# A change to a kernel

A Trainium2 kernel in raw Bass. Each change is traced through the code before it is run; then its result is given, and at the end why.

## The inputs

From the reference program:

~~~python
kernel_name = 'mk_vit_tower_d2_tok_img1024_r4_7f2948'
~~~

The reference program's inputs, by name, type and shape:

~~~text
x: float32 [8, 3, 256, 256]
L0_tok_scharr: float32 [2, 1, 3, 3]
L0_attn_w_qkv: float32 [256, 768]
L0_attn_b_qkv: float32 [768]
L0_attn_w_proj: float32 [256, 256]
L0_attn_b_proj: float32 [256]
L0_ffn_weight: float32 [256, 256]
L1_attn_W_qkv: float32 [768, 256]
L1_attn_b_qkv: float32 [768]
L1_attn_W_proj: float32 [256, 256]
L1_attn_b_proj: float32 [256]
L1_attn_proj_mat: float32 [64, 16]
L1_ffn_clip_x: float32 [1]
L1_ffn_clip_down: float32 [1]
L1_ffn_w_gate: float32 [704, 256]
L1_ffn_w_up: float32 [704, 256]
L1_ffn_w_down: float32 [256, 704]
~~~

## The kernel

This version passes the check below. Parts that the changes do not touch are left out, as marked.

~~~python
from contextlib import ExitStack
import concourse.bass as bass
from concourse import mybir
F32 = mybir.dt.float32
BF16 = mybir.dt.bfloat16
ALU = mybir.AluOpType
ACT = mybir.ActivationFunctionType
AX = mybir.AxisListType
RMAX = bass.bass_isa.ReduceOp.max
RADD = bass.bass_isa.ReduceOp.add
P = 128
IMG, CH, S, D = 8, 3, 256, 256
T = S // P
# ... lines 14 to 19 left out
MC = (HID + P - 1) // P
# ... lines 21 to 25 left out
GROUPS = 8
# ... lines 27 to 29 left out
GRAY = (0.2989, 0.587, 0.114)
# ... lines 31 to 42 left out
def later(b):
    return not (isinstance(b, int) and b == 0)
def present(i):
    return {k: not isinstance(i, int) or 0 <= i + k < IMG for k in range(-5, 6)}
def run_steps(engine, step, behind, ahead):
    for i in range(-ahead, behind + 1):
        step(i)
    with engine.Fori(behind + 1, IMG - ahead) as i:
        step(i)
    for i in range(IMG - ahead, IMG + behind):
        step(i)
def first(b):
    return isinstance(b, int) and b == 0
# ... lines 56 to 68 left out
def build(nc, x, scharr, w0, b0, wp0, bp0, wt, w1, b1, wp1, bp1, pm, clip_x, clip_d, wg, wu, wd, out):
    with ExitStack() as ctx:
# ... lines 71 to 81 left out
        scale = [sb(f"ffn_scale{i}", [P, MC]) for i in range(2)]
# ... lines 83 to 85 left out
        per_image_layers(nc, x, scharr, w0, b0, wp0, bp0, wt, w1, b1, wp1, bp1, pm, clip_x, clip_d, wg, wu, wd,
                         hall, xall, ident, identb, ones, small, stat, wT, wdT, scale, dcols, sig, xmaxs)
        gated_feed_forward(nc, hall, xall, ident, identb, small, stat, wT, wdT, scale, dcols, sig, xmaxs, out)
def per_image_layers(nc, x, scharr, w0, b0, wp0, bp0, wt, w1, b1, wp1, bp1, pm, clip_x, clip_d, wg, wu, wd,
                     hall, xall, ident, identb, ones, small, stat, wT, wdT, scale, dcols, sig, xmaxs):
    with ExitStack() as ctx:
# ... lines 92 to 95 left out
        def sem(name):
            return ctx.enter_context(nc.semaphore(name))
# ... lines 98 to 113 left out
        xin = sb("xin", [P, CH * T, D])
        gpad = sb("gpad", [P, T, D + 2])
# ... lines 116 to 119 left out
        h = [sb(f"h{i}", [P, T, D]) for i in range(3)]
        hb = [sb(f"hb{i}", [P, T, D]) for i in range(2)]
        bst = [sb(f"bst{i}", [P, T, 6]) for i in range(4)]
        mv = [sb(f"mv{i}", [P, T, 2]) for i in range(4)]
        vare = [sb(f"vare{i}", [P, T]) for i in range(4)]
        rstd = [sb(f"rstd{i}", [P, T]) for i in range(4)]
        fence = sb("fence", [P, 8])
        xn = [sb("xn_tokens", [P, T, D]), *[sb("xn", [P, T, D])] * 2]
        xt = sb("xt", [P, KC, S])
        qkf = [sb(f"qkf{i}", [P, 4, S]) for i in range(2)]
        parts = [sb(f"parts{i}", [P, PARTS, 4, S], BF16) for i in range(2)]
        qs0 = sb("qs0", [AUG, NH, S], BF16)
        ks0 = sb("ks0", [AUG, NH, S], BF16)
        qks1 = sb("qks1", [AUG, NH // 2, 2, 2, S], BF16)
        va = [sb(f"va{i}", [P, T, NH, VW]) for i in range(2)]
        negm = [sb(f"negm{i}", [P, T, NH]) for i in range(2)]
        negk = sb("negk", [P, T, NH])
        mres = [sb(f"mres{i}", [P, T, NH]) for i in range(2)]
        mpart = [sb(f"mpart{i}", [P, T, P // NH, NH], BF16) for i in range(2)]
        mt = [sb(f"mt{i}", [PARTS * NH, S], BF16) for i in range(2)]
        pt = sb("pt", [P, 4, 2, T, S])
        kp = sb("kp", [P, T, NH * NF])
        qp = sb("qp", [P, NH // 2, S])
        kvt = sb("kvt", [P, D])
        kvd = sb("kvd", [P, NH // 2, 2, VW])
        outt = sb("outt", [P, SLOTS * S])
# ... lines 146 to 152 stand in the diff
        qpb = qp[:].rearrange("p q s -> p (q s)").bitcast(BF16)
        wn = [ptf[:, i * MC * D:(i + 1) * MC * D].rearrange("p (m d) -> p m d", d=D) for i in range(2)]
        wdn = kpf[:, 0:KC * HID].rearrange("p (c n) -> p c n", c=KC)
        wq = [qpb[:, i * MC * D:(i + 1) * MC * D].rearrange("p (m d) -> p m d", d=D) for i in range(2)]
        wdq = outt[:].bitcast(BF16)[:, 0:KC * HID].rearrange("p (c n) -> p c n", c=KC)
        diag = kpf[:, KC * HID:KC * HID + KC * P].rearrange("p (c n) -> p c n", c=KC)
        winv = sb("ffn_winv", [P, 2 * MC + KC])
        dscale = sb("ffn_dscale", [P, KC])
        clip = sb("ffn_clip", [P, 2])
        w_rows = [P] * (MC - 1) + [HLAST]
        score = [psum(f"score{i}", [P, 2, 512]) for i in range(2)]
        heads_out = psum("heads_out", [P, 2, 512])
        bank = [psum(f"bank{i}", [P, 512]) for i in range(2)]
        o_slots = heads_out[:, :, :].rearrange("p a (b s) -> p (a b) s", b=2)
        o_view = heads_out[:, :, :].rearrange("p t (n e) -> p t n e", e=VW)
        score_b = [k[:, :, :].bitcast(BF16) for k in score]
        heads_b = heads_out[:, :, :].bitcast(BF16)
        places = [bank[0][:, :], bank[1][:, :], score[0], score[1], heads_out]
        def place(name):
            return places[PLACE[name]]
        max_ps = [(heads_out[:, 0, :] if PLACE[n] == 4 else place(n)).bitcast(BF16) for n in ("max0", "max1")]
        taps_in = sem("taps_in")
        qkv_in = sems("qkv_in", 2)
        square_in = sems("square_in", 2)
        misc_in = sem("misc_in")
        taps_zeros = sem("taps_zeros")
        row_zeros = sem("row_zeros")
        rows_in = sem("rows_in")
        diagonal_set = sem("diagonal_set")
        pad_zeros = sem("pad_zeros")
        consts = sem("consts")
        bands = sem("bands")
        ones_rows = sem("ones_rows")
        bias_scaled = sem("bias_scaled")
        tern_sum = sem("tern_sum")
        tern_mean = sem("tern_mean")
        tern_set = sem("tern_set")
        pm_split = sem("pm_split")
        pms_in = sem("pms_in")
        w8_in = sems("w8_in", 3)
        w8_rows = sem("w8_rows")
        w8_scaled = sems("w8_scaled", 3)
        w8_round = sems("w8_round", 3)
        w8_diag = sem("w8_diag")
        w8_ps = sem("w8_ps")
        w8_done = sem("w8_done")
        clip_exp = sem("clip_exp")
# ... lines 200 to 206 stand in the diff
        conv_ps = sem("conv_ps")
        edge_abs = sem("edge_abs")
        h0_done = sem("h0_done")
        stats = sems("stats", 4)
        aggr = sems("aggr", 4)
        rstd_done = sems("rstd_done", 4)
        ln_done = sems("ln_done", 4)
        xt_ps = sems("xt_ps", 3)
        xt_done = sems("xt_done", 3)
        qkv_ps = sems("qkv_ps", 2)
        qk_f32 = sems("qk_f32", 2)
        high = sems("high", 2)
        rest = sems("rest", 2)
        v_done = sems("v_done", 2)
        stack_in = sems("stack_in", 2)
        s_ps = sem("s_ps")
        smax = sems("smax", 2)
        msplit = sems("msplit", 2)
        mt_ps = sems("mt_ps", 2)
        mt_done = sems("mt_done", 2)
        mrow_in = sems("mrow_in", 2)
        st_ps = sem("st_ps")
        exp_done = sem("exp_done")
        pv_done = sem("pv_done")
        outt_done = sems("outt_done", 2)
        outb_ps = sems("outb_ps", 2)
# ... lines 233 to 257 left out
        def _(sp):
# ... lines 259 to 262 left out
            def load_x(b):
                if later(b):
                    sp.wait_ge(gray_done, b * 2)
                sp.dma_start(xin[:], x[b].rearrange("c (t p) w -> p (c t) w", p=P)).then_inc(x_in, 16)
            def write_padded(b):
                sp.wait_ge(gray_done, b * 2 + 2)
                sp.dma_start(padded[1:S + 1].rearrange("(t p) c -> p t c", p=P), gpad[:]).then_inc(padded_out, 16)
            def read_columns(b):
                sp.wait_ge(padded_out, b * 16 + 16)
                if first(b):
# ... lines 273 to 343 left out
            def step(i):
# ... lines 345 to 350 left out
                if here[3]:
                    write_padded(i + 3)
                    if first(i + 3):
# ... lines 354 to 359 left out
                if here[2]:
                    for pi in range(PARTS):
                        stack_part(i + 2, 0, pi)
                    if first(i + 2):
                        stack_projection()
                if here[3] and here[4] and not first(i + 3):
# ... lines 366 to 368 left out
            run_steps(nc.sync, step, 0, 4)
        @block.gpsimd
        def _(pool):
# ... lines 372 to 375 left out
            g.memset(gpad[:], 0.0).then_inc(pad_zeros, 1)
# ... lines 377 to 385 left out
                               (small[:, 2:4], -0.5), (small[:, 4:5], FEAT_EPS), (small[:, 5:6], ROUND),
                               (small[:, 6:7], -ROUND), (ones[:], 1.0),
                               (kvd[:], 0.0), (va[0][:, :, :, HD + 1:VW], 0.0), (va[1][:, :, :, HD + 1:VW], 0.0),
                               (va[0][:, :, :, HD:HD + 1], 1.0), (va[1][:, :, :, HD:HD + 1], 1.0),
                               (mpart[0][:], 0.0), (mpart[1][:], 0.0)):
                g.memset(dst, value).then_inc(consts, 1)
            pool.wait_ge(consts, N_CONST - 2)
            g.affine_select(out=ident[:], in_=ident[:], compare_op=ALU.not_equal, fill=1.0, base=0,
                            pattern=[[-1, P]], channel_multiplier=1).then_inc(consts, 1)
            pool.wait_ge(consts, N_CONST - 1)
            g.tensor_copy(identb[:], ident[:]).then_inc(consts, 1)
            pool.wait_ge(consts, N_CONST)
            g.memset(ks0[STACK:AUG], 1.0).then_inc(ones_rows, 1)
            pool.wait_ge(ones_rows, 1)
            g.memset(pms[STACK:AUG], 1.0).then_inc(ones_rows, 1)
            pool.wait_ge(ones_rows, 2)
            def rstd_of(b, k):
                pool.wait_ge(aggr[k], b * 2 + 2)
                g.tensor_tensor(vare[k][:], mv[k][:, :, 1], small[:, 0:2], ALU.add).then_inc(rstd_done[k], 1)
                pool.wait_ge(rstd_done[k], b * 2 + 1)
                g.tensor_tensor(rstd[k][:], vare[k][:], small[:, 2:4], ALU.pow).then_inc(rstd_done[k], 1)
            def add_bias(b, L, tokens_done):
                pool.wait_ge(tokens_done, b + 1)
                if first(b):
                    pool.wait_ge(square_in[L], N_SQUARE[L])
                if later(b):
# ... lines 412 to 417 stand in the diff
            def step(i):
                here = present(i)
                if here[0]:
                    add_bias(i, 0, h0_done)
                if here[-1]:
                    rstd_of(i - 1, 1)
                    rstd_of(i - 1, 2)
                if here[1]:
                    rstd_of(i + 1, 0)
                if here[-1]:
# ... lines 428 to 437 stand in the diff
            def make_bands():
                dve.wait_ge(diagonal_set, 5)
                dve.wait_ge(taps_zeros, 1)
                dve.wait_ge(taps_in, N_TAPS)
                for dy in range(3):
                    for o in range(2):
                        tap = taps[:, 3 * o + dy:3 * o + dy + 1]
                        band, mask = wconv[0:3 * STRIP, o, :], diagonal[:, dy:dy + STRIP]
                        if dy == 0:
                            v.tensor_scalar(band, mask, tap, None, ALU.mult).then_inc(bands, 1)
                        else:
                            v.scalar_tensor_tensor(band, mask, tap, band, ALU.mult, ALU.add).then_inc(bands, 1)
                    dve.wait_ge(bands, 2 * (dy + 1))
            def empty_rows():
                for k in range(2):
                    v.memset(wn[k][HLAST:P, MC - 1, :], 1.0).then_inc(w8_rows, 1)
                    v.memset(wT[k][:, :, HID:MC * P], 0.0).then_inc(w8_rows, 1)
                v.memset(wdT[HLAST:P, MC - 1, :], 0.0).then_inc(w8_rows, 1)
            def round_weights(k):
                w, q = ((wn[0], wq[0]), (wn[1], wq[1]), (wdn, wdq))[k]
                sc = (scale[0][:], scale[1][:], dscale[:])[k]
                n = KC if k == 2 else MC
                iv = winv[:, k * MC:k * MC + n]
                dve.wait_ge(w8_in[k], 16 if k == 2 else 32)
                if k == 0:
                    dve.wait_ge(w8_rows, 5)
                v.tensor_reduce(sc, w, AX.X, ALU.max, apply_absolute_value=True).then_inc(w8_scaled[k], 1)
                dve.wait_ge(w8_scaled[k], 1)
                v.tensor_scalar(sc, sc, 1.0 / QMAX, None, ALU.mult).then_inc(w8_scaled[k], 1)
                dve.wait_ge(w8_scaled[k], 2)
                v.reciprocal(iv, sc).then_inc(w8_scaled[k], 1)
                dve.wait_ge(w8_scaled[k], 3)
                for m in range(n):
                    v.tensor_scalar(w[:, m, :], w[:, m, :], iv[:, m:m + 1], ROUND, ALU.mult,
                                    ALU.add).then_inc(w8_scaled[k], 1)
                dve.wait_ge(w8_scaled[k], 3 + n)
                v.tensor_scalar(q, w, ROUND, None, ALU.subtract).then_inc(w8_round[k], 1)
                if k == 2:
                    for c in range(KC):
# ... lines 477 to 492 stand in the diff
                dve.wait_ge(edge_abs, b + 1)
                if later(b):
                    dve.wait_ge(hb_done[0], b)
                v.tensor_tensor(h[0][:], edge[:, 0], edge[:, 1], ALU.add).then_inc(h0_done, 1)
            def tokens_of(b, k, t):
                return h[k][:, t, :] if k < 3 else hall[:, b, t * D:(t + 1) * D]
            def norm_stats(b, k):
                src_done = (h0_done, h_add[0], h2_done, h_add[1])[k]
                dve.wait_ge(src_done, b + 1)
                if k == 3:
                    v.memset(fence[:, 4:5], 0.0)
                for t in range(T):
                    v.bn_stats(bst[k][:, t, :], tokens_of(b, k, t)).then_inc(stats[k], 1)
                dve.wait_ge(stats[k], b * 2 + 2)
                v.memset(fence[:, k:k + 1], 0.0)
                for t in range(T):
                    v.bn_aggr(mv[k][:, t, :], bst[k][:, t, :]).then_inc(aggr[k], 1)
            def norm_apply(b, k):
                dve.wait_ge(rstd_done[k], b * 2 + 2)
                for t in range(T):
                    dst = xn[k][:, t, :] if k < 3 else xall[:, b, t * D:(t + 1) * D]
                    v.tensor_scalar(dst, tokens_of(b, k, t), mv[k][:, t, 0:1], rstd[k][:, t:t + 1], ALU.subtract,
                                    ALU.mult).then_inc(ln_done[k], 1)
            def largest(b):
                dve.wait_ge(ln_done[3], b * 2 + 2)
                v.memset(fence[:, 5:6], 0.0)
                v.tensor_reduce(xmaxs[:, b, :], xall[:, b, :], AX.X, ALU.max,
                                apply_absolute_value=True).then_inc(xmax_done, 1)
            def values(b, L):
                if first(b):
# ... lines 523 to 526 left out
                v.tensor_tensor(va[L][:, :, :, 0:HD], src, bias, ALU.add).then_inc(v_done[L], 1)
# ... lines 528 to 536 left out
            def split_max(b, L):
                n, per = msplit[L], (GROUPS, T)[L]
                dve.wait_ge(smax[L], b * per + per)
                v.tensor_copy(mpart[L][:, :, 0, :], negm[L][:]).then_inc(n, 1)
                dve.wait_ge(n, b * 4 + 1)
                v.tensor_tensor(mres[L][:], negm[L][:], mpart[L][:, :, 0, :], ALU.subtract).then_inc(n, 1)
                dve.wait_ge(n, b * 4 + 2)
                v.tensor_copy(mpart[L][:, :, 1, :], mres[L][:]).then_inc(n, 1)
                dve.wait_ge(n, b * 4 + 3)
                v.tensor_tensor(mpart[L][:, :, 2, :], mres[L][:], mpart[L][:, :, 1, :],
                                ALU.subtract).then_inc(n, 1)
            def score_max(b, groups):
                for g in groups:
                    t, n = g // 4, 4 * (g % 4)
                    dve.wait_ge(s_ps, b * GROUPS + (g + 1))
# ... lines 552 to 555 left out
            def query_max(b, t):
                dve.wait_ge(f_ps, b * 4 + (t + 1))
                v.tensor_reduce(negm[1][:, t, :], feats[t], AX.X, ALU.max, negate=True).then_inc(smax[1], 1)
            def key_max(b, t):
# ... lines 560 to 562 left out
                v.tensor_tensor(kp[:, t, :].rearrange("p (n f) -> p n f", f=NF), feats[t],
                                negk[:, t, :].unsqueeze(2).to_broadcast([P, NH, NF]),
                                ALU.add).then_inc(ksub, 1)
# ... lines 566 to 571 left out
            def normalise(b, L):
                dve.wait_ge(outb_ps[L], b + 1)
                if L == 0:
                    v.reciprocal(rec[L][:], o_view[:, :, :, HD]).then_inc(rec_done[L], 1)
                else:
                    v.tensor_scalar(den[:], o_view[:, :, :, HD], DEN_EPS, None, ALU.add).then_inc(den_done, 1)
                    dve.wait_ge(den_done, b + 1)
                    v.reciprocal(rec[L][:], den[:]).then_inc(rec_done[L], 1)
                dve.wait_ge(rec_done[L], b + 1)
                v.tensor_tensor(ao[:].rearrange("p t (n e) -> p t n e", e=HD), o_view[:, :, :, 0:HD],
                                rec[L][:].unsqueeze(3).to_broadcast([P, T, NH, HD]),
                                ALU.mult).then_inc(norm_done[L], 1)
            def residual(b, L):
# ... lines 585 to 587 left out
                v.tensor_tensor(dst, place(f"proj{L}").rearrange("p (t d) -> p t d", t=T), hb[L][:], ALU.add).then_inc(h_add[L], 1)
            def ternary_residual(b):
                if later(b):
                    dve.wait_ge(hb_done[1], b)
                dve.wait_ge(ffn_ps, b + 1)
                v.tensor_tensor(h[2][:], place("ternary").rearrange("p (t d) -> p t d", t=T), h[1][:], ALU.add).then_inc(h2_done, 1)
            def scale_key_bias():
                dve.wait_ge(qkv_in[0], N_QKV)
                v.tensor_scalar(bqk[0][:, 2:4], bqk[0][:, 2:4], 0.25, None, ALU.mult).then_inc(bias_scaled, 1)
            def weights():
                dve.wait_ge(clip_exp, 1)
                v.tensor_scalar(clip[:], clip[:], 1.0, None, ALU.add).then_inc(clip_set, 1)
# ... lines 600 to 603 left out
                v.tensor_scalar(pmf[:], pmf[:], 0.5, None, ALU.mult).then_inc(n, 1)
# ... lines 605 to 613 left out
                v.tensor_reduce(stat[:, 4:5], wtern[:], AX.XY, ALU.add,
# ... lines 615 to 617 left out
                v.tensor_scalar(stat[:, 6:7], stat[:, 5:6], 1.0 / (D * D), TERN_EPS, ALU.mult, ALU.max).then_inc(n, 1)
# ... lines 619 to 621 left out
                v.tensor_scalar(wtern[:], wtern[:], stat[:, 7:8], ROUND, ALU.mult, ALU.add).then_inc(n, 1)
# ... lines 623 to 625 left out
                v.tensor_scalar(wtern[:], wtern[:], -1.0, stat[:, 6:7], ALU.max, ALU.mult).then_inc(n, 1)
            def step(i):
# ... lines 628 to 647 left out
                    norm_stats(i - 1, 2)
                if here[0]:
                    score_max(i, (4,))
                if here[-1]:
                    norm_apply(i - 1, 2)
                if here[0]:
                    score_max(i, (5, 6, 7))
                    split_max(i, 0)
                if here[1]:
                    tokens(i + 1)
                    norm_stats(i + 1, 0)
                if here[-2]:
                    normalise(i - 2, 1)
                if here[-1]:
                    split_high(i - 1, 1)
                if here[1]:
                    norm_apply(i + 1, 0)
                    if first(i + 1):
                        empty_rows()
                        round_weights(0)
                if here[-1]:
                    split_middle(i - 1, 1)
                    split_low(i - 1, 1)
                if here[-2]:
                    residual(i - 2, 1)
                    norm_stats(i - 2, 3)
# ... lines 674 to 685 stand in the diff
                    split_low(i + 1, 0)
                    if first(i + 1):
# ... lines 688 to 708 stand in the diff
                act.wait_ge(conv_ps, b + 1)
                a.activation(edge.rearrange("p o t d -> p o (t d)"), place("edges")[:, :, :],
                             ACT.Abs, scale=0.5).then_inc(edge_abs, 1)
            def turned(b, k):
                if first(b) and k == 0:
                    act.wait_ge(consts, N_CONST)
                act.wait_ge(xt_ps[k], b + 1)
                a.activation(xt[:].rearrange("p c s -> p (c s)"), place(f"turn{k}"),
                             ACT.Copy).then_inc(xt_done[k], 1)
            def biased(b, L, qk):
                if first(b) and qk == 0:
                    act.wait_ge(qkv_in[L], N_QKV)
                    if L == 0:
                        act.wait_ge(bias_scaled, 1)
                act.wait_ge(qkv_ps[L], b * 3 + (qk + 1))
                for c in range(KC):
                    j = 2 * qk + c
                    a.activation(qkf[L][:, j, :], place(f"{'qk'[qk]}{L}")[:, c * S:(c + 1) * S], ACT.Identity,
                                 bias=bqk[L][:, j:j + 1],
# ... lines 728 to 735 stand in the diff
                a.activation(mt[L][:], max_ps[L][0:PARTS * NH, 0:S], ACT.Copy).then_inc(mt_done[L], 1)
            def softmax_exp(b, groups):
                for g in groups:
                    act.wait_ge(st_ps, b * GROUPS + (g + 1))
                    if g >= 4:
                        act.wait_ge(pv_done, b * 4 + (g // 2 - 1))
                    a.activation(pt[:, g % 4].rearrange("p h t s -> p h (t s)"), score[g % 2][:, :, :],
                                 ACT.Exp).then_inc(exp_done, 1)
            def key_exp(b, g):
                act.wait_ge(ksub, b * 2 + (g + 1))
                a.activation(kp[:, g, :], kp[:, g, :], ACT.Exp, bias=small[:, 4:5]).then_inc(kexp, 1)
            def query_exp(b, g):
                act.wait_ge(qf_ps, b * 2 + (g + 1))
                a.activation(qp[:, 4 * g:4 * g + 4, :].rearrange("p q s -> p (q s)"),
                             score[g][:, :, :].rearrange("p a s -> p (a s)"), ACT.Exp,
                             bias=small[:, 4:5]).then_inc(qexp, 1)
            def key_values(b):
                act.wait_ge(kvt_ps, b + 1)
                a.activation(kvt[:], place("kv")[:, 0:D], ACT.Copy).then_inc(kvt_done, 1)
            def heads_to_sbuf(b, L):
                act.wait_ge(pv_done if L == 0 else o1_ps, b * 4 + 4 if L == 0 else b + 1)
                a.activation(outt[:], heads_out[:, :, :].rearrange("p a s -> p (a s)"),
                             ACT.Copy).then_inc(outt_done[L], 1)
            def clip_exponents():
                act.wait_ge(misc_in, N_MISC)
                a.activation(clip[:], stat[:, 0:2], ACT.Exp, scale=-1.0).then_inc(clip_exp, 1)
            def turned_weights():
                for k in range(2):
                    act.wait_ge(w8_ps, k + 1)
                    a.activation(wT[k][:, :, 0:HID], score_b[k][:, :, 0:HID], ACT.Copy).then_inc(w8_done, 1)
                act.wait_ge(w8_ps, 3)
                a.activation(wdT[:, 0:4, :].rearrange("p m d -> p (m d)"), heads_b[:, 0, :],
                             ACT.Copy).then_inc(w8_done, 1)
                a.activation(wdT[:, 4, :], heads_b[:, 1, 0:D], ACT.Copy).then_inc(w8_done, 1)
                a.activation(wdT[0:HLAST, 5, :], heads_b[0:HLAST, 1, D:2 * D], ACT.Copy).then_inc(w8_done, 1)
                act.wait_ge(w8_ps, 4)
                a.activation(dcols[:], bank[0][:, 0:D], ACT.Copy).then_inc(w8_done, 1)
            def heads_turned(b, L):
                act.wait_ge(at_ps[L], b + 1)
                a.activation(at[:].rearrange("p c s -> p (c s)"), place(f"heads{L}"), ACT.Copy).then_inc(at_done[L], 1)
# ... lines 776 to 801 stand in the diff
                    heads_turned(i - 1, 0)
                if here[-2]:
                    key_exp(i - 2, 0)
                    key_exp(i - 2, 1)
                if here[1]:
                    edge_maps(i + 1)
                if here[0] and first(i):
                    turned_weights()
                if here[-1]:
                    turned(i - 1, 1)
                if here[-2]:
                    key_values(i - 2)
                    query_exp(i - 2, 0)
                    query_exp(i - 2, 1)
                if here[-1]:
                    turned(i - 1, 2)
                if here[-2]:
                    heads_to_sbuf(i - 2, 1)
                if here[-1]:
                    biased(i - 1, 1, 0)
                if here[0]:
                    max_rows(i, 0)
                if here[-1]:
                    biased(i - 1, 1, 1)
                    high_parts(i - 1, 1)
                if here[-2]:
                    heads_turned(i - 2, 1)
            run_steps(nc.scalar, step, 2, 1)
        @block.tensor
        def _(pe):
# ... lines 832 to 843 left out
            def conv(i, k, o):
                b, edges = i + k, place("edges")
                if o == 0:
                    fill("edges", i, edge_abs, 1, 1, -k)
                    pe.wait_ge(columns_in, b * N_COLS + N_COLS)
                    if first(b):
# ... lines 850 to 857 left out
            def turn_tokens(i, k, site):
                dst = fill(f"turn{site}", i, xt_done[site], 1, 1, -k)
                if first(i + k) and site == 0:
                    pe.wait_ge(consts, N_CONST)
                pe.wait_ge(ln_done[site], (i + k) * 2 + 2)
                turn(xn[site], dst).then_inc(xt_ps[site], 1)
            def queries_keys(i, k, L, qk):
                dst = fill(f"{'qk'[qk]}{L}", i, qk_f32[L], 4, 2 * qk + 2, -k)
                if qk == 0:
                    if first(i + k):
                        pe.wait_ge(qkv_in[L], N_QKV)
                    pe.wait_ge(xt_done[2 * L], i + k + 1)
                for c in range(KC):
                    for kc in range(KC):
                        col = (2 * qk + c) * P
                        last = mm(dst[:, c * S:(c + 1) * S], wqkv[L][:, kc, col:col + P], xt[:, kc, :],
                                  start=(kc == 0), stop=(kc == KC - 1))
                last.then_inc(qkv_ps[L], 1)
# ... lines 876 to 881 left out
            def value_product(i, k, L):
                dst = fill(f"v{L}", i, v_done[L], 1, 1, -k)
                square(dst, xt, wqkv[L][:, :, 2 * D:3 * D]).then_inc(qkv_ps[L], 1)
# ... lines 885 to 892 left out
            def row_scores(i, k, groups):
# ... lines 894 to 896 left out
                for g in groups:
                    t = g // 4
                    dst = scores[g % 2].fill(pe, i, smax[0], GROUPS, g + 1, -k)
# ... lines 900 to 904 left out
            def attend(i, k, r):
                b = i + k
                if r == 0:
                    pe.wait_ge(v_done[0], b + 1)
                    heads.fill(pe, i, outt_done[0], 1, 1, -k)
                pe.wait_ge(exp_done, b * GROUPS + (2 * r + 2))
                for kt in range(T):
                    for j in range(4):
                        g = 2 * r + j // 2
                        last = mm(o_slots[VW * j:VW * (j + 1), r, :], va[0][:, kt, 4 * r + j, :],
                                  pt[:, g % 4, j % 2, kt, :], start=(kt == 0), stop=(kt == T - 1))
                last.then_inc(pv_done, 1)
            def column_scores(i, k, groups):
                b = i + k
                if groups[0] == 0:
                    pe.wait_ge(mrow_in[0], b * 16 + 16)
                    if first(b):
                        pe.wait_ge(ones_rows, 2)
                for g in groups:
                    dst = scores[g % 2].fill(pe, i, exp_done, GROUPS, g + 1, -k)
# ... lines 925 to 929 left out
                    last.then_inc(st_ps, 1)
# ... lines 931 to 938 left out
            def features(i, k, qk, t):
                b = i + k
                if qk == 0 and t == 0:
                    pe.wait_ge(stack_in[1], b * N_STACK[1] + N_STACK[1])
                    if first(b):
# ... lines 944 to 990 left out
            def turn_normalised(i, k, L):
                dst = fill(f"heads{L}", i, at_done[L], 1, 1, -k)
                pe.wait_ge(norm_done[L], i + k + 1)
                turn(ao, dst).then_inc(at_ps[L], 1)
# ... lines 995 to 1003 left out
                dst = fill("ternary", i, h2_done, 1, 1, -k)
                pe.wait_ge(xt_done[1], b + 1)
                if isinstance(b, int) and b == 0:
                    pe.wait_ge(tern_set, 5)
                square(dst, xt, wtern).then_inc(ffn_ps, 1)
            def turn_weights(i):
                for k in range(2):
                    scores[k].fill(pe, i, w8_done, 0, k + 1, 0)
                    pe.wait_ge(w8_round[k], 1)
                    for kc in range(KC):
                        for m, n in enumerate(w_rows):
                            last = tr(score_b[k][:, kc, m * P:m * P + n], wq[k][0:n, m, kc * P:(kc + 1) * P],
                                      identb[0:n, 0:n])
                    last.then_inc(w8_ps, 1)
                heads.fill(pe, i, w8_done, 0, 5, 0)
                pe.wait_ge(w8_round[2], 1)
                for m, n in enumerate(w_rows):
                    for kc in range(KC):
                        col = (m % 4) * D + kc * P
                        last = tr(heads_b[0:n, m // 4, col:col + P], wdq[:, kc, m * P:m * P + n], identb[:])
                last.then_inc(w8_ps, 1)
                buffers[0].fill(pe, i, w8_done, 0, 6, 0)
                pe.wait_ge(w8_diag, KC)
                for kc in range(KC):
                    last = mm(bank[0][:, kc * P:(kc + 1) * P], ones[:], diag[:, kc, :], start=True, stop=True)
                last.then_inc(w8_ps, 1)
            def step(i):
# ... lines 1031 to 1060 stand in the diff
                if here[-1]:
                    turn_normalised(i, -1, 0)
                if here[-2]:
                    features(i, -2, 1, 1)
                if here[-1]:
                    project(i, -1, 0)
                if here[1]:
                    conv(i, 1, 0)
                if here[1]:
                    conv(i, 1, 1)
                if here[0] and first(i):
                    turn_weights(i)
                if here[0]:
                    row_scores(i, 0, (0, 1))
                if here[-1]:
                    turn_tokens(i, -1, 1)
                if here[-2]:
                    key_values(i, -2)
                if here[0]:
                    row_scores(i, 0, (2, 3))
                if here[-1]:
                    ternary(i, -1)
                if here[-2]:
                    query_features(i, -2, 0)
                    turn_key_values(i, -2)
                    query_features(i, -2, 1)
# ... lines 1087 to 1090 left out
                if here[-1]:
                    turn_tokens(i, -1, 2)
                if here[0]:
                    row_scores(i, 0, (6, 7))
                if here[-1]:
                    queries_keys(i, -1, 1, 0)
                    queries_keys(i, -1, 1, 1)
# ... lines 1098 to 1101 left out
                if here[-1]:
                    value_product(i, -1, 1)
# ... lines 1104 to 1111 left out
            run_steps(nc.tensor, step, 2, 1)
def gated_feed_forward(nc, hres, xall, ident, identb, small, stat, wT, wdT, scale, dcols, sig, xmaxs, out):
    with ExitStack() as ctx:
# ... lines 1115 to 1118 left out
        def sem(name):
            return ctx.enter_context(nc.semaphore(name))
# ... lines 1121 to 1185 left out
        def _(pool):
            g = nc.gpsimd
            def hidden(c):
                for j, m in enumerate(POOL_UNITS):
                    pool.wait_ge(up_copied, c * NPU + (j + 1))
                    g.tensor_tensor(hid[:, c, m * CTOK:(m + 1) * CTOK], pool_gate[:, j, :], pool_up[:, j, :],
                                    ALU.mult).then_inc(pool_hid, 1)
# ... lines 1193 to 1195 left out
            for b in range(IMG):
                pool.wait_ge(scaled, b + 1)
                g.tensor_tensor(hres[:, b, :], tmp[:, b % 2].rearrange("p t d -> p (t d)"), hres[:, b, :],
                                ALU.add).then_inc(out_done, 1)
        @block.scalar
        def _(act):
            a = nc.scalar
            def copy_turned(c):
                act.wait_ge(xqt_ps, c + 1)
                a.activation(xqT[:, c, :], turned_ps[c % 2], ACT.Copy).then_inc(xqt_done, 1)
            def hidden(c, between=None):
                for m in range(MC):
# ... lines 1208 to 1210 left out
                    if m in POOL_UNITS:
                        j = POOL_UNITS.index(m)
                        if later(c):
                            act.wait_ge(pool_hid, c * NPU + (j + 1 - NPU))
                        a.activation(pool_gate[:, j, :], gu[m % GU][:, 0, :], ACT.Silu,
                                     scale=scale_x[0][:, m:m + 1]).then_inc(pool_silu, 1)
                        a.activation(pool_up[:, j, :], gu[m % GU][:, 1, :], ACT.Copy,
                                     scale=scale_x[1][:, m:m + 1]).then_inc(up_copied, 1)
                    else:
                        a.activation(act_gate[:, m % GU, :], gu[m % GU][:, 0, :], ACT.Silu,
                                     scale=scale_x[0][:, m:m + 1]).then_inc(silu, 1)
# ... lines 1222 to 1237 left out
        def _(dve):
            v = nc.vector
            def scales(k):
# ... lines 1241 to 1243 left out
                v.tensor_scalar(stat[:, 16 + k:17 + k], stat[:, 10 + k:11 + k], sig[:, k:k + 1], 1.0 / QMAX,
                                ALU.mult, ALU.mult).then_inc(stat_set, 1)
# ... lines 1246 to 1250 left out
            def round_input(c):
                v.tensor_scalar(yx[:], x_chunks[:, c, :], stat[:, 14:15], ROUND, ALU.mult, ALU.add).then_inc(x_round, 1)
# ... lines 1253 to 1258 left out
            for i in range(2):
                v.tensor_scalar(scale_x[i][:], scale[i][:], stat[:, 16:17], None, ALU.mult).then_inc(x_scales, 1)
# ... lines 1261 to 1270 left out
            def hidden(c, between=None):
                for j, m in enumerate(DVE_UNITS):
                    if m == 2 and later(c):
# ... lines 1274 to 1279 left out
                    v.scalar_tensor_tensor(hid[:, c, m * CTOK:(m + 1) * CTOK], gu[m % GU][:, 1, :],
                                           scale_x[1][:, m:m + 1], act_gate[:, m % GU, :], ALU.mult,
                                           ALU.mult).then_inc(hid_done, 1)
            def scale_hidden(c, k):
                if c > 0:
                    dve.wait_ge(h_round, c * 2 + (k - 1))
                v.tensor_scalar(yh[:, k, :], hid[:, c, k * HALF:(k + 1) * HALF], stat[:, 15:16], ROUND,
                                ALU.mult, ALU.add).then_inc(h_scaled, 1)
# ... lines 1288 to 1293 left out
            def output(c, j):
# ... lines 1295 to 1297 left out
                v.tensor_tensor(tmp[:, j], down_of[c % 2][j].rearrange("p (t d) -> p t d", t=2),
                                dcols_h[:].unsqueeze(1).to_broadcast([P, 2, D]), ALU.mult).then_inc(scaled, 1)
# ... lines 1300 to 1308 left out
            v.tensor_scalar(dcols_h[:], dcols[:], stat[:, 17:18], None, ALU.mult).then_inc(dcols_set, 1)
# ... lines 1310 to 1320 left out
        def _(pe):
# ... lines 1322 to 1337 left out
            def hidden(c, first=False):
                for m in range(MC):
                    if not (first and m < GU):
                        up_read(c, m - GU)
                    if first and m in BETWEEN:
# ... lines 1343 to 1399 left out
~~~

## The check

Each version is built for the chip and then run in the instruction-level simulator with its race detector on. The run must end, and the outputs must be finite and agree with the reference within bounds. A version can fail by a data race, a semaphore race, a deadlock, NaN or inf, wrong values, a read of memory that it has not written, or a refusal by the build. The simulator fills memory that was never written with NaN and refuses most reads of bytes that still belong to an earlier tile.

## Change 1, to the kernel above

~~~diff
--- before.py
+++ after.py
@@ -146,7 +146,6 @@
         den = sb("den", [P, T, NH])
         rec = [sb(f"rec{i}", [P, T, NH]) for i in range(2)]
         ao = sb("ao", [P, T, D])
-        gray_r = ao
         at = sb("at", [P, KC, S])
         ptf = pt[:].rearrange("p g h t s -> p (g h t s)")
         kpf = kp[:].rearrange("p t n -> p (t n)")
@@ -200,7 +199,7 @@
         clip_set = sem("clip_set")
         xmax_done = sem("xmax_done")
         x_in = sem("x_in")
-        gray_red_done = sem("gray_red_done")
+        gray_scaled = sem("gray_scaled")
         gray_done = sem("gray_done")
         padded_out = sem("padded_out")
         columns_in = sem("columns_in")
@@ -412,6 +411,12 @@
                     pool.wait_ge(h_add[L], b)
                 g.tensor_tensor(hb[L][:], h[2 * L][:], bproj[L][:].unsqueeze(1).to_broadcast([P, T, D]),
                                 ALU.add).then_inc(hb_done[L], 1)
+            def gray(b):
+                pool.wait_ge(gray_scaled, b * CH + CH)
+                g.tensor_tensor(xin[:, 0:2, :], xin[:, 0:2, :], xin[:, 2:4, :], ALU.add).then_inc(gray_done, 1)
+                pool.wait_ge(gray_done, b * 2 + 1)
+                pool.wait_ge(padded_out, b * 16)
+                g.tensor_tensor(gpad[:, :, 1:D + 1], xin[:, 0:2, :], xin[:, 4:6, :], ALU.add).then_inc(gray_done, 1)
             def ternary_mean():
                 pool.wait_ge(tern_sum, 1)
                 g.partition_all_reduce(stat[:, 5:6], stat[:, 4:5], P, RADD).then_inc(tern_mean, 1)
@@ -428,10 +433,12 @@
                     add_bias(i - 1, 1, h2_done)
                 if here[-2]:
                     rstd_of(i - 2, 3)
+                if here[2] and not first(i + 2):
+                    gray(i + 2)
                 if here[1]:
                     if first(i + 1):
                         ternary_mean()
-            run_steps(nc.gpsimd, step, 2, 1)
+            run_steps(nc.gpsimd, step, 2, 2)
         @block.vector
         def _(dve):
             v = nc.vector
@@ -477,16 +484,11 @@
                         v.tensor_scalar(diag[:, c, :], ident[:], dscale[:, c:c + 1], None,
                                         ALU.mult).then_inc(w8_diag, 1)
             def gray(b):
-                if first(b):
-                    dve.wait_ge(pad_zeros, 1)
-                if later(b):
-                    dve.wait_ge(padded_out, b * 16)
-                dve.wait_ge(gray_red_done, b + 1)
-                v.scalar_tensor_tensor(gray_r[:], xin[:, 2:4, :], GRAY[1], gray_r[:], ALU.mult,
-                                       ALU.add).then_inc(gray_done, 1)
-                dve.wait_ge(gray_done, b * 2 + 1)
-                v.scalar_tensor_tensor(gpad[:, :, 1:D + 1], xin[:, 4:6, :], GRAY[2], gray_r[:], ALU.mult,
-                                       ALU.add).then_inc(gray_done, 1)
+                dve.wait_ge(pad_zeros, 1)
+                dve.wait_ge(gray_scaled, CH)
+                v.tensor_tensor(xin[:, 0:2, :], xin[:, 0:2, :], xin[:, 2:4, :], ALU.add).then_inc(gray_done, 1)
+                dve.wait_ge(gray_done, 1)
+                v.tensor_tensor(gpad[:, :, 1:D + 1], xin[:, 0:2, :], xin[:, 4:6, :], ALU.add).then_inc(gray_done, 1)
             def tokens(b):
                 if first(b):
                     dve.wait_ge(consts, N_CONST)
@@ -674,12 +676,17 @@
                     norm_apply(i - 2, 3)
                     largest(i - 2)
                 if here[2]:
-                    gray(i + 2)
                     if first(i + 2):
+                        gray(i + 2)
                         make_bands()
                         scale_key_bias()
                 if here[-1]:
                     values(i - 1, 1)
+                    query_max(i - 1, 0)
+                    query_max(i - 1, 1)
+                    split_max(i - 1, 1)
+                if here[0]:
+                    normalise(i, 0)
                 if here[1]:
                     split_high(i + 1, 0)
                     split_middle(i + 1, 0)
@@ -688,21 +695,15 @@
                         round_weights(1)
                         round_weights(2)
                         weights()
-                if here[-1]:
-                    query_max(i - 1, 0)
-                    query_max(i - 1, 1)
-                    split_max(i - 1, 1)
-                if here[0]:
-                    normalise(i, 0)
             run_steps(nc.vector, step, 2, 2)
         @block.scalar
         def _(act):
             a = nc.scalar
-            def gray_red(b):
+            def gray_scale(b):
                 act.wait_ge(x_in, b * 16 + 16)
-                if later(b):
-                    act.wait_ge(gray_done, b * 2)
-                a.activation(gray_r[:], xin[:, 0:2, :], ACT.Copy, scale=GRAY[0]).then_inc(gray_red_done, 1)
+                for c in range(CH):
+                    plane = xin[:, c * T:c * T + T, :]
+                    a.activation(plane, plane, ACT.Copy, scale=GRAY[c]).then_inc(gray_scaled, 1)
             def edge_maps(b):
                 if later(b):
                     act.wait_ge(h0_done, b)
@@ -728,8 +729,6 @@
                                  scale=0.25 if qk == 1 and L == 0 else 1.0).then_inc(qk_f32[L], 1)
             def high_parts(b, L):
                 act.wait_ge(qk_f32[L], b * 4 + 4)
-                if L == 0 and later(b):
-                    act.wait_ge(st_ps, b * GROUPS)
                 a.activation(parts[L][:, 0], qkf[L][:], ACT.Copy).then_inc(high[L], 1)
             def max_rows(b, L):
                 act.wait_ge(mt_ps[L], b + 1)
@@ -776,26 +775,22 @@
             def step(i):
                 here = present(i)
                 if here[-1]:
-                    softmax_exp(i - 1, range(0, 4))
+                    softmax_exp(i - 1, range(0, 6))
+                if here[1]:
+                    gray_scale(i + 1)
                 if here[0]:
                     turned(i, 0)
-                if here[1]:
-                    gray_red(i + 1)
-                if here[-1]:
-                    softmax_exp(i - 1, (4,))
+                if here[-1]:
+                    softmax_exp(i - 1, (6, 7))
                 if here[0]:
                     biased(i, 0, 0)
                 if here[-1]:
-                    softmax_exp(i - 1, (5,))
+                    heads_to_sbuf(i - 1, 0)
                 if here[0]:
                     biased(i, 0, 1)
                     high_parts(i, 0)
                     if first(i):
                         clip_exponents()
-                if here[-1]:
-                    softmax_exp(i - 1, (6, 7))
-                if here[-1]:
-                    heads_to_sbuf(i - 1, 0)
                 if here[-2]:
                     max_rows(i - 2, 1)
                 if here[-1]:
@@ -1031,30 +1026,28 @@
                 here = present(i)
                 if here[-1]:
                     column_scores(i, -1, (2, 3))
-                if here[0]:
-                    turn_tokens(i, 0, 0)
-                if here[-1]:
                     attend(i, -1, 0)
                     column_scores(i, -1, (4,))
                 if here[0]:
-                    queries_keys(i, 0, 0, 0)
+                    turn_tokens(i, 0, 0)
                 if here[-1]:
                     column_scores(i, -1, (5,))
                     attend(i, -1, 1)
-                if here[0]:
-                    queries_keys(i, 0, 0, 1)
-                if here[-1]:
                     column_scores(i, -1, (6, 7))
                     attend(i, -1, 2)
                 if here[0]:
-                    value_product(i, 0, 0)
-                if here[-1]:
-                    attend(i, -1, 3)
+                    queries_keys(i, 0, 0, 0)
                 if here[-2]:
                     features(i, -2, 0, 0)
                     features(i, -2, 0, 1)
                 if here[-1]:
+                    attend(i, -1, 3)
+                if here[0]:
+                    queries_keys(i, 0, 0, 1)
+                if here[-1]:
                     turn_heads(i, -1, 0)
+                if here[0]:
+                    value_product(i, 0, 0)
                 if here[-2]:
                     features(i, -2, 1, 0)
                     turn_max(i, -2, 1)
~~~

### Trace

1. The hunks in order:
   - The alias `gray_r = ao` goes.
   - Semaphore `gray_red_done` becomes `gray_scaled`.
   - Pool gains `gray(b)`, working on `xin`, `gpad`, `gray_done` and `padded_out`, and is called for images 1 to 7. Its `run_steps` becomes (2, 2).
   - DVE `gray` becomes plain adds and runs for image 0 only.
   - DVE moves `query_max`, `split_max(.,1)` and `normalise(i,0)` before the `split_*(i+1,0)` calls.
   - ACT `gray_scale` scales three planes of `xin` in place.
   - `high_parts` loses its `st_ps` wait.
   - ACT and PE steps are reordered.

2. Are the planes right? T=2, so `xin[:, c * T:c * T + T, :]` is 0:2, 2:4, 4:6, and each plane is incremented once. Image b ends at `gray_scaled` = 3b+3, which is what Pool waits for; DVE waits for 3 at image 0. The first add writes 0:2. The second waits for `gray_done` at 2b+1, then reads 0:2 and 4:6. The sum keeps the weights 0.2989, 0.587 and 0.114. Operands are fp32 SBUF tensors of equal shape, and PSUM, which the Trainium skill forbids GpSimd, is not among them.

3. Two engines now raise `gray_done`. Can a wait be met by the wrong one? DVE raises 1 and 2. Pool's `gray(1)` waits for `gray_scaled` 6, which needs ACT's `gray_scale(1)`, which needs `x_in` 32. That needs `load_x(1)`, which waits for `gray_done` 2. So Pool's first increment is always the third, and `gray(1)` waits for 3 with 2 already reached. For b=4 the base is 8, the inner wait 9, the end 10. The chain orders every increment.

4. Is `xin` overwritten too early? `sp.wait_ge(gray_done, b * 2)` is met after the second add of b-1, the last reader. ACT's in-place writes come before that add through `gray_scaled`, so the ACT wait on `gray_done` that was removed is covered by `x_in`.

5. `gpad`: Pool waits for `padded_out` at b*16, the completed store of b-1. Image 0 is guarded by `pad_zeros`. The DRAM tensor `padded` is less obvious: `write_padded(b)` waits only for `gray_done`, while the column reads of b-1 may still be in flight. The Trainium skill says that two DMAs on one queue are not ordered without a semaphore. In Pool step b-2, `rstd_of(i + 1, 0)` stands before `gray(i + 2)` and waits for `aggr[0]` of image b-1. That follows `tokens(b-1)`, `edge_abs`, `conv_ps` and `columns_in`. The reads have therefore landed.

6. Pool's trips are now -2 to 2 by hand, a loop over 3, 4, 5, then 6 to 9. At -2 the only candidate is image 0, which is excluded. At -1 it does `rstd_of(0,0)`, `gray(1)`, `ternary_mean`. In the loop `gray` covers 5 to 7; at 6, `here[2]` is false; 9 finishes `rstd_of(7,3)`. No image is missed or out of range.

7. Does removing `act.wait_ge(st_ps, b * GROUPS)` expose `parts[0]` to the stack DMAs of b-1? In the new ACT step, `softmax_exp(i - 1, (6, 7))` precedes `biased` and `high_parts(i, 0)`. Its g=7 waits for `st_ps` at (i-1)*8+8 = i*8, the very value dropped. For i=3 that is 24 either way. The wait survives in another call.

8. Can ACT and PE now lock? At a middle step i, ACT does exps 0 to 5, `gray_scale(i+1)`, `turned(i,0)`, exps 6 and 7, `biased(i,0,0)`, `heads_to_sbuf`, `biased(i,0,1)`.
   - Exps 4 and 5 need one `attend`; PE gives `attend 0` before groups 4 and 5.
   - `turn_tokens(i,0)` before group 5 needs `ln_done[0]` from DVE step i-1.
   - Exps 6 and 7 need `attend 1` and groups 6 and 7, issued before `queries_keys(i,0,0,0)`, which needs `turned`, earlier on ACT.
   - `attend 3` needs eight exps, already past. `heads_to_sbuf` then needs it, and `queries_keys(...,1)` follows on PE.

   The queue orders agree.

9. `xt` and `value_product(i,0)`, now after `turn_heads`: the next overwrite is `turned(i-1,1)`, which waits for `xt_ps[1]` from a later PE transpose. The Trainium skill has matmuls complete in program order, so the read is over. `outt` and `pt` keep their order too: `heads_to_sbuf(i-1,0)` waits for `pv_done` before the next image's exps.

10. `ao` without the gray alias has two `normalise` writers. `normalise(i,0)` waits for `outb_ps[0]` from PE step i+1, after `turn_normalised(i-2,1)` in step i. The opposite direction is ordered likewise.

11. DVE reorder: does `query_max(j-1)` before `split_*(j+1,0)` close a cycle? `features(j-1)` sits in PE step j+1, after `queries_keys(j+1,0,0)`, and `turn_heads(j)` follows. None of these needs `parts[0]` of j+1; its first user is `row_scores(j+1)`, later in that step. `stack_in[1]` for j-1 must however not stand behind `stack_part(j+1,0)` on the SP queue. The lines issuing it are left out. SP runs with behind 0, and the layer-1 splits of j-1 come earlier in DVE step j than `split_*(j+1,0)`. Nothing printed shows the bad order.

12. Does Pool's blocking `gray(i+2)` starve ACT? It waits for `gray_scale(i+2)` in ACT step i+1, behind `softmax_exp(i, 0..5)`. That work needs `rstd_of(i+1,0)` and the Pool step i statistics, all before `gray`. At the start, `gray(1)` needs only ACT's first call of step 0, and `ternary_mean` after it is needed only by `weights()`. DVE, free of `gray(b)`, waits for less than before.

13. Weighing: no certain fault was found. The riskiest new access is Pool's `gpad` write and the `padded` store behind it, closed by `pool.wait_ge(padded_out, b * 16)` and by `rstd_of(i + 1, 0)` standing before `gray`. The residual risk is a deadlock through the unseen SP order. The forecast is a pass.

Verdict before the run: it passes the check (chance of passing: 82 in 100).

### Result

The version passed the check. It also gave the right result on a Trainium2 chip.

## Why change 1 passed

A near version deadlocked:

~~~text
DeadlockException: Deadlock detected!
simulate(): machine quiescent with 32 timeline(s) still parked — deadlock:
  core 0 I-1358: parked on SemWait { wait: SyncWait { sync_type: semaphore, id: 153, ant_name: Some("rstd_done1"), wait_mode: sem_ge_imm, wait_value: Some(14), wait_reg: None }, receive_overhead_ns: 7 }
  core 0 I-1915: parked on SemWait { wait: SyncWait { sync_type: semaphore, id: 161, ant_name: Some("xt_ps1"), wait_mode: sem_ge_imm, wait_value: Some(7), wait_reg: None }, receive_overhead_ns: 8 }
[cut]
~~~

From that version to this one (the hunks that bear on the fault; 6 others are left out):

~~~diff
--- before.py
+++ after.py
@@ -434,10 +434,10 @@
                 if here[-2]:
                     rstd_of(i - 2, 3)
-                if here[2]:
+                if here[2] and not first(i + 2):
                     gray(i + 2)
                 if here[1]:
                     if first(i + 1):
                         ternary_mean()
-            run_steps(nc.gpsimd, step, 2, 1)
+            run_steps(nc.gpsimd, step, 2, 2)
         @block.vector
         def _(dve):
~~~

The easiest place to break is the Pool loop. `present(i)` returns True for every offset when `i` is not an int, so no guard acts inside `engine.Fori(behind + 1, IMG - ahead)`. The code's rule is therefore that `ahead` must cover the largest forward offset. Pool's new `gray(i + 2)` reaches two images ahead, and `run_steps(nc.gpsimd, step, 2, 2)` limits the loop to 3, 4, 5, whose `gray` calls serve images 5 to 7. Steps 6 to 9 use Python ints, so `here[2]` is false at 6.

The near version has `run_steps(nc.gpsimd, step, 2, 1)`. Its loop runs 3 to 6, and step 6 issues `gray(8)`, an image that does not exist. That call waits for `gray_scaled` 8*3+3 = 27, while ACT scales eight images and stops at 24. Pool stops there, after `rstd_of(5, 1)` and before step 7's `rstd_of(6, 1)`.

The printed waits fit: `rstd_done1` 14 is 6*2+2, in `norm_apply(6, 1)`, and `xt_ps1` 7 is `turned(6, 1)`, downstream of it. Pool's own parked wait is not among the printed lines, so its place is derived from the code.

With `ahead` 2, step -2 is also traced. There `not first(i + 2)` keeps Pool from repeating image 0, which DVE handles.

The trace in hindsight. Step 6 decided it: the trips -2 to 2, 3 to 5 and 6 to 9 recount correctly, and `gray` stays within image 7.

Step 12 is false at "`gray(1)` needs only ACT's first call of step 0": ACT must first pass `edge_maps(0)` in step -1, which waits for `conv_ps` 1, and Pool's second add also waits for `padded_out` 16. Neither closes a cycle.

Step 11 rested on left-out SP lines, and step 10 partly on left-out PE lines. The pass settles the doubt about a deadlock through SP order for the simulated run. Step 13 named `gpad` as the riskiest access, although the loop bound was the nearer danger.

To carry over. When work with a forward offset moves to another engine's step in this kernel, compare that offset with the engine's `ahead` in `run_steps`. Evaluate the last `Fori` trip by hand, because `present` guards nothing when `i` is symbolic.
